# A change to a kernel

A Trainium2 kernel in raw Bass. Each change is traced through the code before it is run; then its result is given, and at the end why.

## The kernel

This version passes the check below. Parts that the changes do not touch are left out, as marked.

~~~python
from contextlib import ExitStack
import concourse.bass as bass
from concourse import mybir
ALU = mybir.AluOpType
ACT = mybir.ActivationFunctionType
AX = mybir.AxisListType
F32 = mybir.dt.float32
F32R = mybir.dt.float32r
BF16 = mybir.dt.bfloat16
U32 = mybir.dt.uint32
I32 = mybir.dt.int32
P = 128
D = 128
NB = 16
S = 512
NT = S // P
TILES = NB * NT
E = 8
TOPA = 2
TOPF = 4
CAP = 256
H = 8
DK = 16
C = 64
# ... lines 25 to 31 left out
ZW = 1024
def bcast(ap, shape):
    return ap.to_broadcast(shape) if hasattr(ap, "to_broadcast") else ap.broadcast_to(shape)
def past(eng, semaphore, value):
    if not isinstance(value, int) or value > 0:
        eng.wait_ge(semaphore, value)
def adaln_block(nc, x, gate_wT, q_w, k_w, v_wT, fmT, norm_c, o_wT, lin0, lin0_b, s1w1, s1b1, s1w2, s1b2, fgateT,
                ew1, ew3, ew2, shw1, shw3, shw2, lin1, lin1_b, s2w1, s2b1, s2w2, s2b2, cT, wmod, out):
    ctx = ExitStack()
    with ctx:
        def sb(name, shape, dt=F32):
            return ctx.enter_context(nc.sbuf_tensor(name, shape, dt))
        def sem(name):
            return ctx.enter_context(nc.semaphore(name))
# ... lines 46 to 51 stand in the diff
        identb = sb("identb", [P, P], BF16)
        headm = sb("headm", [P, P])
        parity = sb("parity", [P, 2])
        causal = sb("causal", [P, C])
        tri = sb("tri", [P, P], BF16)
        ones = sb("ones", [P, P], BF16)
        sel24 = sb("sel24", [3 * E, E, P], BF16)
        eslot = sb("eslot", [P, E])
        erow = sb("erow", [P, NB, E])
        mods = sb("mods", [P, 6, NB])
        gF = sb("gF", [P, E])
        mat = sb("mat", [P, 6, P])
        bias = sb("bias", [P, 6])
# ... lines 65 to 90 stand in the diff
        cT_s = ph.enter_context(nc.sbuf_tensor("cT_s", [P, NB], F32))
        wmod_s = ph.enter_context(nc.sbuf_tensor("wmod_s", [P, 6 * P], F32))
        normc = ph.enter_context(nc.sbuf_tensor("normc", [P, 1], F32))
        sgn = ph.enter_context(nc.sbuf_tensor("sgn", [P, NB], F32))
        xh = ph.enter_context(nc.sbuf_tensor("xh", [P, 2, NT, D], F32))
        hT = ph.enter_context(nc.sbuf_tensor("hT", [P, 2, S], F32))
        q1s = ph.enter_context(nc.sbuf_tensor("q1s", [P, 2, S], F32))
        qT = ph.enter_context(nc.sbuf_tensor("qT", [P, 2, S], F32))
        tw = [ph.enter_context(nc.sbuf_tensor(f"tw{i}", [P, TILES, E], F32)) for i in range(4)]
        ta = [ph.enter_context(nc.sbuf_tensor(f"ta{i}", [P, TILES], F32)) for i in range(3)]
        selp = ph.enter_context(nc.sbuf_tensor("selp", [P, TILES, E], F32))
        selb = ph.enter_context(nc.sbuf_tensor("selb", [P, TILES, E], BF16))
        MASKS = 18
        NW0, NW1 = 7, 1 + 6 + 6 + 8
        EARLY = 2
# ... lines 106 to 110 left out
        s_z = [sem("first_rows_zeroed"), sem("other_rows_zeroed")]
# ... lines 112 to 114 left out
        s_wcopy = sem("folded_copied")
# ... lines 116 to 157 left out
        with nc.Block() as block:
            @block.sync
            def _(sp):
                xv = x.rearrange("b (i p) d -> p (b i) d", p=P)
                q = TILES // 4
                for n in range(4):
                    sp.dma_start(x_all[:, n * q:(n + 1) * q, :], xv[:, n * q:(n + 1) * q, :]).then_inc(s_x[n], 16)
                    if n == 0:
                        for dst, src in ((cT_s[:, :], cT), (wmod_s[:, :], wmod), (q_raw[:, :], q_w),
                                         (fm[:, :, :], fmT.rearrange("f k c -> k f c")), (gA[:, :], gate_wT),
                                         (normc[:, :], norm_c), (kw_raw[:, :, :], k_w.rearrange("e k c -> k e c"))):
                            sp.dma_start(dst, src).then_inc(s_w0, 16)
                zr = CAP * E * ROW // (P * ZW)
                def zero_rows(b):
                    sp.dma_start(hs[b * CAP * E:(b + 1) * CAP * E, :].rearrange("(p r) w -> p (r w)", p=P)
                                 .rearrange("p (r w) -> p r w", w=ZW),
                                 zero[:, :, :].to_broadcast([P, zr, ZW])).then_inc(s_z[b >= EARLY], 16)
                sp.wait_ge(s_zero, 1)
                for b in range(EARLY):
                    zero_rows(b)
                for n, src in enumerate((lin0, s1w1, s1w2, lin1, s2w1, s2w2)):
                    sp.dma_start(mat[:, n, :], src).then_inc(s_w1, 16)
                for n, src in enumerate((lin0_b, s1b1, s1b2, lin1_b, s2b1, s2b2)):
                    sp.dma_start(bias[:, n:n + 1], src).then_inc(s_w1, 16)
                for dst, src in ((oT[:, :], o_wT), (gF[:, :], fgateT), (vT[:, :, :], v_wT.rearrange("e c k -> c e k")),
# ... lines 183 to 186 left out
                                 (w3s[:, E:E + SH, :], shw3.rearrange("d (s h) -> d s h", s=SH)),
                                 (w2s[:, E:E + SH, :], shw2.rearrange("(s h) d -> h s d", s=SH))):
# ... lines 189 to 194 stand in the diff
                with eng.Fori(1, NB // 2 - 1) as ii:
                    for u in range(2):
# ... lines 197 to 200 left out
            def _(pool):
                made = [0]
                def link(ins):
                    made[0] += 1
                    ins.then_inc(s_mask, 1)
                    pool.wait_ge(s_mask, made[0])
                pool.memset(zero[:, :, :], 0.0).then_inc(s_zero, 1)
# ... lines 208 to 230 left out
                link(pool.iota(eslot[:, :], [[-1, E]], base=E, channel_multiplier=0,
                               allow_small_or_imprecise_dtypes=True))
# ... lines 233 to 238 stand in the diff
                act.activation(cT_s[:, :], cT_s[:, :], ACT.Silu).then_inc(s_silu, 1)
                act.wait_ge(s_fold, 1)
                act.activation(q1T[:, :], bank[6][:, 0:P], ACT.Copy).then_inc(s_wcopy, 1)
                act.activation(q2T[:, :], bank[6][:, P:2 * P], ACT.Copy).then_inc(s_wcopy, 1)
                for e in range(E):
                    act.wait_ge(s_fold, 2 + e)
                    act.activation(k1T[:, e, :], bank[e % 4][:, 0:P], ACT.Copy)
                    act.activation(k2T[:, e, :], bank[e % 4][:, P:2 * P], ACT.Copy).then_inc(s_wcopy, 1)
# ... lines 247 to 249 left out
                def step(i, u, at):
# ... lines 251 to 254 left out
                    if at:
                        act.wait_ge(s_hb, i)
                        act.activation(hq[:, bass.ds((i - 1) * NT, NT), 0:D],
                                       bank[6][:, :].rearrange("p (i d) -> p i d", d=D), ACT.Copy).then_inc(s_hqh, 1)
                    if at < NB:
                        act.wait_ge(s_qp, i + 1)
                        past(act, s_qf, i - 1)
                        act.activation(q1s[:, u, :], bank[2 + 2 * u][:, :], ACT.Copy).then_inc(s_q1, 1)
                    if at:
                        act.wait_ge(s_qb, i)
                        act.activation(hq[:, bass.ds((i - 1) * NT, NT), D:ROW],
                                       bank[7][:, :].rearrange("p (i d) -> p i d", d=D), ACT.Copy).then_inc(s_hqq, 1)
# ... lines 267 to 270 left out
            def _(pe):
                pe.wait_ge(s_w0, 16 * NW0)
                pe.wait_ge(s_silu, 1)
                for j in range(6):
                    mm = pe.matmul(bank[7][:, j * NB:(j + 1) * NB], wmod_s[:, j * P:(j + 1) * P], cT_s[:, :],
                                   start=True, stop=True)
                mm.then_inc(s_mod, 1)
                pe.wait_ge(s_bd, 1)
                mm = pe.matmul(bank[6][:, 0:2 * P], q_raw[:, :], fm[:, 0:2, :].rearrange("p f c -> p (f c)"),
                               start=True, stop=True)
                mm.then_inc(s_fold, 1)
                for e in range(E):
                    if e >= 4:
                        pe.wait_ge(s_wcopy, 2 + e - 3)
                    pe.matmul(bank[e % 4][:, 0:2 * P], kw_raw[:, e, :], fm[:, 2:4, :].rearrange("p f c -> p (f c)"),
                              start=True, stop=True).then_inc(s_fold, 1)
                pe.wait_ge(s_wcopy, 2 + E)
                pe.wait_ge(s_mask, MASKS)
                pe.wait_ge(s_mods, 1)
                def step(i, u, at):
                    if at < NB:
                        pe.wait_ge(s_xh, i + 1)
                        past(pe, s_hT, i)
                        for k in range(NT):
                            mm = pe.transpose(bank[0][:, k * P:(k + 1) * P], xh[:, u, k, :], ident[:, :])
                        mm.then_inc(s_xT, 1)
                    if at:
                        past(pe, s_lg, i - 1)
                        for k in range(NT):
                            mm = pe.matmul(bank[1][:, k * E:(k + 1) * E], hT[:, 1 - u, k * P:(k + 1) * P], gA[:, :],
                                           start=True, stop=True)
                        mm.then_inc(s_lgp, 1)
                        past(pe, s_hqh, i - 1)
                        for k in range(NT):
                            mm = pe.transpose(bank[6][:, k * P:(k + 1) * P], hT[:, 1 - u, k * P:(k + 1) * P],
                                              ident[:, :])
                        mm.then_inc(s_hb, 1)
# ... lines 308 to 313 left out
                    if at:
                        pe.wait_ge(s_qf, i)
                        past(pe, s_hqq, i - 1)
                        for k in range(NT):
                            mm = pe.transpose(bank[7][:, k * P:(k + 1) * P], qT[:, 1 - u, k * P:(k + 1) * P],
                                              ident[:, :])
                        mm.then_inc(s_qb, 1)
# ... lines 321 to 327 left out
            def _(dve):
                count = [0]
                def link(ins):
                    count[0] += 1
                    ins.then_inc(s_ch, 1)
                    dve.wait_ge(s_ch, count[0])
                def stats_of(n):
                    q = TILES // 4
                    dve.wait_ge(s_x[n], 16)
                    with dve.Fori(n * q // NT, (n + 1) * q // NT) as tt:
                        for i in range(NT):
                            dve.bn_stats(stats[:, NT * tt + i, :], x_all[:, NT * tt + i, :]).then_inc(s_ch, 1)
# ... lines 340 to 357 left out
                dve.sem_inc(s_mods, 1)
# ... lines 359 to 362 left out
                dve.sem_inc(s_var, 1)
# ... lines 364 to 400 left out
                dve.sem_inc(s_e0, 1)
                link(dve.tensor_tensor(left, one, two, ALU.add))
                link(dve.tensor_copy(selb[:, :, :], left))
                dve.sem_inc(s_selb, 1)
# ... lines 405 to 423 left out
                for s, oh in enumerate((one, two)):
# ... lines 425 to 431 left out
                    link(dve.tensor_reduce(row, prod, AX.X, ALU.add))
                    link(dve.tensor_scalar(idxg[:, :, s], row, 2.0, None, ALU.mult))
                    link(dve.tensor_scalar(kept, kept, -FAR, FAR, ALU.mult, ALU.add))
                    link(dve.tensor_tensor(row, row, kept, ALU.add))
                    link(dve.tensor_copy(idxs[:, :, s], row))
        ph.close()
        ph = ExitStack()
        def tb(name, shape, dt=F32):
            return ph.enter_context(nc.sbuf_tensor(name, shape, dt))
        RING = 4
        AHEAD = 2
# ... lines 443 to 448 stand in the diff
        kr = tb("kr", [P, NCH - 1, P])
        vx = tb("vx", [P, 2, NCH, 4, 2, DK])
# ... lines 451 to 454 left out
        ob = tb("ob", [P, 2, 2, P])
        s_scat = sem("rows_scattered")
# ... lines 457 to 462 stand in the diff
        s_ke = sem("k1_copied")
        s_kf = sem("k_features")
# ... lines 465 to 476 left out
        s_ot = sem("attended_turned")
        s_oe = sem("attended_rows_ready")
# ... lines 479 to 489 stand in the diff
        h2 = tb("h2", [P, S])
        bst = tb("bst", [P, NT, 6])
        mv = tb("mv", [P, NT, 2])
        v4 = tb("v4", [P, NT])
# ... lines 494 to 500 stand in the diff
        s_onc = sem("heads_copied")
        s_y = sem("projected")
        s_yc = sem("gated")
        s_yT = sem("gated_turned")
# ... lines 505 to 507 left out
        s_fT = sem("ff_turned")
# ... lines 509 to 529 left out
        with nc.Block() as block:
            @block.gpsimd
            def _(pool):
# ... lines 533 to 541 left out
                def scatter(b):
                    pool.wait_ge(s_scat, 16 * NT * TOPA * b)
# ... lines 544 to 546 left out
                    pool.drain()
                    for i in range(NT):
                        for s in range(TOPA):
                            k = i * TOPA + s
                            scatter_tile(srow[:, i, :], sidx[:, k:k + 1])
# ... lines 552 to 558 stand in the diff
                        pool.indirect_dma_start(gst[:, k, :], None, halves,
                                                bass.IndirectOffsetOnAxis(gidx[:, k:k + 1], 0),
                                                bounds_check=2 * G * CAP - 1, oob_is_err=False).then_inc(s_g, 16)
                def batch(b, at):
                    if there(at - 3):
                        pool.wait_ge(s_h2, b - 2)
                        pool.tensor_copy(h_all[:, bass.ds((b - 3) * NT, NT), :],
                                         h2[:, :].rearrange("p (i d) -> p i d", d=D)).then_inc(s_hk, 1)
                    if there(at - 1):
# ... lines 568 to 577 stand in the diff
            def _(sp):
                hv = hs.rearrange("(g a p) w -> g p a w", a=2, p=P)
                ov = hs[:, 0:D].rearrange("(g a p) d -> g p a d", a=2, p=P)
                def load(g, slot):
                    sp.dma_start(rows[:, slot, :, :], hv[g]).then_inc(s_ld[slot], 16)
                def batch(b, at):
                    last = at == NB - 1
                    for e in range(E):
                        g = b * E + e
                        if not last or e < E - AHEAD - RING:
                            sp.wait_ge(s_t, g + AHEAD + 1)
                            if e == E - AHEAD - RING:
                                sp.wait_ge(s_scat, 16 * NT * TOPA * (b + 2))
                            load(g + AHEAD + RING, (e + AHEAD) % RING)
                        sp.wait_ge(s_oe, g + 1)
                        sp.dma_start(ov[g], ob[:, e % 2, :, :]).then_inc(s_os[e % 2], 16)
                sp.wait_ge(s_scat, 16 * NT * TOPA)
                for e in range(RING):
                    load(e, e)
                for e in range(AHEAD):
                    sp.wait_ge(s_t, e + 1)
                    load(RING + e, e)
                rounds(sp, batch, NB)
                for i in range(2):
                    sp.wait_ge(s_os[i], 16 * G // 2)
            @block.scalar
# ... lines 604 to 609 stand in the diff
                    for p in (0, 1):
                        r = slice(32 * p, 32 * p + 32)
                        ins = act.activation(qx[r, e % 2, :, p, :],
                                             turned[r, e % RING, 1, :].rearrange("r (n t) -> r n t", t=C), ACT.Copy)
                    ins.then_inc(s_qa, 1)
                def first_k(n):
                    act.wait_ge(s_k, n + 1)
                    past(act, s_kf, n)
                    act.activation(k1s[:, :], bank[5][:, 0:2 * P], ACT.Copy).then_inc(s_ke, 1)
# ... lines 619 to 626 left out
                def keep_k(n):
                    act.wait_ge(s_kt, n + 1)
                    act.activation(kr[:, :, :].rearrange("p n c -> p (n c)"), bank[4][:, 0:3 * P],
                                   ACT.Copy).then_inc(s_kte, 1)
                def keep_outputs(g):
                    act.wait_ge(s_o, g + 1)
                    act.activation(oTs[:, :], bank[7][:, 0:2 * P], ACT.Copy).then_inc(s_oc, 1)
                def output_rows(g, b, e):
                    act.wait_ge(s_ot, g + 1)
                    past(act, s_os[e % 2], 16 * (b * (E // 2) + e // 2))
                    act.activation(ob[:, e % 2, :, :].rearrange("p a c -> p (a c)"), bank[4][:, 0:2 * P],
                                   ACT.Copy).then_inc(s_oe, 1)
                def step(b, e):
                    if e == 0:
                        act.wait_ge(s_onT, b + 1)
                        act.activation(jt[:, :], bank[3][:, :], ACT.Copy).then_inc(s_onc, 1)
# ... lines 643 to 646 left out
                    elif e == 4:
                        act.wait_ge(s_fT, b + 1)
                        act.activation(jt[:, :], bank[3][:, :], ACT.Identity, bias=mods[:, 3, bass.ds(b, 1)],
                                       scale=mods[:, 4, bass.ds(b, 1)]).then_inc(s_fh, 1)
                    elif e == 5:
                        act.wait_ge(s_l0, b + 1)
                        act.activation(jm[:, :], bank[3][:, :], ACT.Identity, bias=bias[:, 0:1]).then_inc(s_l0c, 1)
                    elif e == 6:
                        act.wait_ge(s_w1, b + 1)
                        act.activation(js[:, :], bank[3][:, :], ACT.Silu, bias=bias[:, 1:2]).then_inc(s_sg, 1)
                def batch(b, at):
                    last = at == NB - 1
                    for e in range(E):
# ... lines 660 to 669 left out
                        if follows:
                            act.wait_ge(s_te, g + 2)
# ... lines 672 to 683 left out
                act.wait_ge(s_te, 1)
# ... lines 685 to 689 left out
            def _(pe):
                def turn(n, e, b):
                    pe.wait_ge(s_ld[e % RING], 16 * (b * (E // RING) + e // RING + 1))
                    for part in range(2):
                        for a in range(2):
                            mm = pe.transpose(bank[2][:, part * 2 * P + a * P:part * 2 * P + (a + 1) * P],
                                              rows[:, e % RING, a, part * D:(part + 1) * D], ident[:, :])
# ... lines 697 to 705 stand in the diff
                        for par in range(2):
                            mm = pe.matmul(bank[6][par * C:(par + 1) * C, n * C:(n + 1) * C],
                                           turned[:, e % RING, 0, n * C:(n + 1) * C], vh[:, par], start=True, stop=True)
                    mm.then_inc(s_v, 1)
                def turn_k(n):
                    pe.wait_ge(s_kf, n + 1)
                    past(pe, s_oe, n - 1)
                    for m in range(NCH - 1):
                        mm = pe.transpose(bank[4][:, m * P:(m + 1) * P],
                                          kx[:, m, :, :].rearrange("p r t -> p (r t)"), ident[:, :])
                    mm.then_inc(s_kt, 1)
                def scores(g, e):
# ... lines 718 to 720 left out
                    for n in range(NCH):
                        mm = pe.matmul(bank[n // 2][:, n % 2 * 4 * C:(n % 2 + 1) * 4 * C],
                                       kx[:, n, :, :].rearrange("p r t -> p (r t)"),
                                       qx[:, e % 2, n, :, :].rearrange("p h t -> p (h t)"), start=True, stop=True)
                        if n % 2:
                            mm.then_inc(s_s, 1)
                def states(g, e):
# ... lines 728 to 730 left out
                    for m in range(NCH - 1):
                        mm = pe.matmul(bank[7][:, m * P:(m + 1) * P], kr[:, m, :],
                                       vx[:, e % 2, m, :, :, :].rearrange("p h r d -> p (h r d)"),
                                       start=True, stop=True)
                    mm.then_inc(s_st, 1)
                def attend(g, e):
                    pe.wait_ge(s_a, 2 * (g + 1))
                    pe.wait_ge(s_ste, g + 1)
                    for n in range(1, NCH):
                        pe.matmul(bank[7][:, n * C:(n + 1) * C], st[:, n - 1, :],
                                  turned[:, e % RING, 1, n * C:(n + 1) * C], start=(n == 1), stop=True,
                                  skip_group_check=True)
                    for n in range(NCH):
                        for p in range(4):
                            mm = pe.matmul(bank[7][32 * p:32 * p + 32, n * C:(n + 1) * C],
                                           vx[:, e % 2, n, p, :, :].rearrange("p r d -> p (r d)"),
                                           att[:, n, p, :], start=False, stop=True, skip_group_check=True)
                    mm.then_inc(s_o, 1)
                def turn_outputs(g):
                    pe.wait_ge(s_oc, g + 1)
                    for a in range(2):
                        mm = pe.transpose(bank[4][:, a * P:(a + 1) * P], oTs[:, a * P:(a + 1) * P], ident[:, :])
# ... lines 753 to 773 stand in the diff
                        pe.wait_ge(s_h2, b)
                        for i in range(NT):
                            mm = pe.matmul(bank[3][:, i * E:(i + 1) * E], h2[:, i * P:(i + 1) * P], gF[:, :],
                                           start=True, stop=True)
                        mm.then_inc(s_rl, 1)
# ... lines 779 to 785 stand in the diff
                    elif e == 6 and there(at):
                        pe.wait_ge(s_l0c, b + 1)
                        product(mat[:, 1, :], jm[:, :]).then_inc(s_w1, 1)
                    elif e == 7 and there(at):
                        pe.wait_ge(s_sg, b + 1)
                        product(mat[:, 2, :], jm[:, :]).then_inc(s_w2, 1)
                def batch(b, at):
                    last = at == NB - 1
                    for e in range(E):
                        g = b * E + e
                        follows = not last or e < E - 1
# ... lines 797 to 813 left out
                pe.wait_ge(s_te, 1)
# ... lines 815 to 820 left out
            def _(dve):
                def k_features(n):
                    dve.wait_ge(s_ke, n + 1)
                    for par in range(2):
                        ins = dve.scalar_tensor_tensor(
                            out=kx[:, :, par, :], in0=bank[5][:, 2 * P:4 * P].rearrange("p (n t) -> p n t", t=C),
# ... lines 827 to 832 stand in the diff
                        r = slice(32 * p, 32 * p + 32)
                        ins = dve.tensor_copy(qx[r, e % 2, :, p, :],
                                              turned[r, e % RING, 1, :].rearrange("r (n t) -> r n t", t=C))
# ... lines 836 to 841 left out
                def sum_states(g, step):
# ... lines 843 to 846 left out
                    else:
                        dve.wait_ge(s_stm, 2 * g + step)
                        dve.tensor_tensor(st[:, step, :], st[:, step, :], st[:, step - 1, :],
                                          ALU.add).then_inc(s_stm if step == 1 else s_ste, 1)
# ... lines 851 to 859 left out
                def combine(b, e):
                    def link(ins):
                        combined[0] += 1
                        ins.then_inc(s_cc, 1)
                        dve.wait_ge(s_cc, COMBINE * b + combined[0])
                    gv = gst[:, :, :].rearrange("p (i s) d -> p i s d", s=TOPA)
                    o = gv[:, :, 0, :]
                    if e == 4:
                        combined[0] = 0
                        dve.wait_ge(s_g, 16 * NT * TOPA * (b + 1))
                        w = wslot[:, bass.ds(b * NT, NT), :].rearrange("p i s -> p (i s)").unsqueeze(2)
# ... lines 871 to 891 stand in the diff
                        ins.then_inc(s_nc, 1)
                        dve.wait_ge(s_nc, NORM * b + normed[0])
                    if e == 2 and there(at):
                        normed[0] = 0
                        dve.wait_ge(s_yT, b + 1)
                        xb = x_all[:, bass.ds(b * NT, NT), :]
                        dve.tensor_tensor(xb, bank[3][:, :].rearrange("p (i d) -> p i d", d=D), xb,
                                          ALU.add).then_inc(s_x2, 1)
                        dve.drain()
                        for i in range(NT):
                            dve.bn_stats(bst[:, i, :], x_all[:, b * NT + i, :])
                        dve.drain()
                        for i in range(NT):
                            dve.bn_aggr(mv[:, i, :], bst[:, i, :])
                        dve.drain()
                    elif e == 3:
# ... lines 908 to 911 left out
                        if there(at):
# ... lines 913 to 916 left out
                            for i in range(NT):
                                ins = dve.tensor_scalar(js[:, i * D:(i + 1) * D], x_all[:, b * NT + i, :],
                                                        mv[:, i, 0:1], r4[:, i:i + 1], ALU.subtract, ALU.mult)
                            ins.then_inc(s_fx, 1)
                    elif e == 7 and there(at):
                        dve.wait_ge(s_w2, b + 1)
                        dve.wait_ge(s_sg, b + 1)
                        past(dve, s_hk, b)
                        past(dve, s_rl, b)
                        dve.scalar_tensor_tensor(out=h2[:, :], in0=bank[3][:, :], scalar=bias[:, 2:3], in1=js[:, :],
                                                 op0=ALU.add, op1=ALU.mult).then_inc(s_h2, 1)
                def batch(b, at):
                    last = at == NB - 1
# ... lines 930 to 935 stand in the diff
                            sum_states(g, 1)
                            sum_states(g, 2)
                            if not last or e < E - 1:
# ... lines 939 to 942 left out
                            combine(b - 1, e)
                dve.memset(vx[:, :, :, :, :, :], 0.0)
# ... lines 945 to 959 stand in the diff
        s_c2 = sem("router_chain")
        s_x0 = sem("router_exponent_in")
        s_x1 = sem("router_exponent_out")
        s_wh = sem("high_parts")
        with nc.Block() as block:
            @block.gpsimd
            def _(pool):
                for n, (w, parts) in enumerate(((w1s, w1p), (w3s, w3p), (w2s, w2p))):
                    pool.wait_ge(s_wh, n + 1)
                    pool.tensor_tensor(parts[:, 1, :, :], w[:, :, :], parts[:, 0, :, :], ALU.subtract)
            @block.scalar
            def _(act):
                for w, parts in ((w1s, w1p), (w3s, w3p), (w2s, w2p)):
                    act.activation(parts[:, 0, :, :], w[:, :, :], ACT.Copy).then_inc(s_wh, 1)
# ... lines 974 to 976 left out
            def _(dve):
                count = [0]
                def link(ins):
                    count[0] += 1
                    ins.then_inc(s_c2, 1)
                    dve.wait_ge(s_c2, count[0])
                left, one, t, w = (v[:, :, :] for v in fw)
                m = fa[0][:, :]
                for k in range(TOPF):
                    src = lg[:, :, :] if k == 0 else left
# ... lines 987 to 994 left out
                dve.sem_inc(s_x0, 1)
# ... lines 996 to 1006 left out
        ph = ExitStack()
# ... lines 1008 to 1044 left out
        with nc.Block() as block:
# ... lines 1046 to 1052 left out
            def _(pool):
                def batch(b, u, first):
                    if u == 0:
                        pool.wait_ge(s_wt, b)
                    pool.tensor_copy(wst[:, u, :, :], w24[:, bass.ds(b * NT, NT), :]).then_inc(s_ws, 1)
# ... lines 1058 to 1061 left out
                    pool.drain()
                    pool.tensor_tensor(low, h, high, ALU.subtract).then_inc(s_hl, 1)
                pairs(pool, batch)
            @block.sync
            def _(sp):
                ov = out.rearrange("b (i p) d -> b p i d", p=P)
                def batch(b, u):
                    sp.wait_ge(s_fin, b + 1)
                    sp.dma_start(ov[b], fin[:, u, :, :]).then_inc(s_out[u], 16)
                for u in range(2):
                    sp.sem_inc(s_out[u], 1)
# ... lines 1073 to 1075 left out
                for u in range(2):
                    sp.wait_ge(s_out[u], 1 + 16 * (NB // 2))
            @block.tensor
            def _(pe):
                def turn_weights(b, u, first):
# ... lines 1081 to 1084 left out
                    for i in range(NT):
                        mm = pe.transpose(w_ps[:, i * P:(i + 1) * P], wst[:, u, i, :], identb[:, :])
                    mm.then_inc(s_wt, 1)
                def up(b, u, n, free):
# ... lines 1089 to 1093 left out
                    for ps, w in ((bank[1 + n % 2], w1p), (bank[3 + n % 2], w3p)):
                        for wk, hk in PASSES:
                            mm = pe.matmul(ps[:, :], w[:, wk, n, :], hp[:, u, hk, :], start=(wk + hk == 0),
                                           stop=(hk == 1))
                    if n < E:
                        pe.wait_ge(s_wtc, b + 1)
                        mm = pe.matmul(bank[5 + n % 2][:, :], sel24[:, n, :], wTs[:, u, :], start=True, stop=True)
                    mm.then_inc(s_eg, 1)
                def down(b, n):
                    pe.wait_ge(s_el, NU * b + n + 1)
                    for wk, hk in PASSES:
                        mm = pe.matmul(bank[0][:, :], w2p[:, wk, n, :], epp[:, n % 2, hk, :],
                                       start=(n + wk + hk == 0), stop=(n == NU - 1 and hk == 1))
                    mm.then_inc(s_ey, 1)
                def tail(b, step):
# ... lines 1109 to 1117 left out
                    else:
                        pe.wait_ge(s_t4, b + 1)
                        for i in range(NT):
                            mm = pe.transpose(bank[7][:, i * P:(i + 1) * P], t3[:, i * P:(i + 1) * P], ident[:, :])
# ... lines 1122 to 1266 left out
~~~

## The check

Each version is built for the chip and then run in the instruction-level simulator with its race detector on. The run must end, and the outputs must be finite and agree with the reference within bounds. A version can fail by a data race, a semaphore race, a deadlock, NaN or inf, wrong values, a read of memory that it has not written, or a refusal by the build. The simulator fills memory that was never written with NaN and refuses most reads of bytes that still belong to an earlier tile.

## Change 1, to the kernel above

~~~diff
--- before.py
+++ after.py
@@ -46,6 +46,7 @@
         hs = nc.dram_tensor("routed_rows", [G * CAP, ROW], F32, kind="Internal").ap()
         halves = hs.rearrange("r (k d) -> (r k) d", k=2)
         bank = [ctx.enter_context(nc.psum_tensor(f"bank{i}", [P, 512], F32)) for i in range(8)]
+        PASSES = ((0, 0), (1, 0), (0, 1))
         x_all = sb("x_all", [P, TILES, D])
         hq = sb("hq", [P, TILES, ROW])
         ident = sb("ident", [P, P])
@@ -65,26 +66,26 @@
         w1s = sb("w1s", [P, E + SH, P])
         w3s = sb("w3s", [P, E + SH, P])
         w2s = sb("w2s", [P, E + SH, P])
-        stats = sb("stats", [P, TILES, 6])
-        mean = sb("mean", [P, TILES])
-        rstd = sb("rstd", [P, TILES])
         lg = sb("lg", [P, TILES, E])
         wslot = sb("wslot", [P, TILES, TOPA])
         idxs = sb("idxs", [P, TILES, TOPA], U32)
         idxg = sb("idxg", [P, TILES, TOPA], U32)
-        w24 = sb("w24", [P, TILES, 3 * E], BF16)
         pa = ExitStack()
         def pb(name, shape, dt=F32):
             return pa.enter_context(nc.sbuf_tensor(name, shape, dt))
-        k1T = pb("k1T", [P, E, P])
-        k2T = pb("k2T", [P, E, P])
         q1T = pb("q1T", [P, P])
         q2T = pb("q2T", [P, P])
+        kp = pb("kp", [P, 2, 2, E, P], F32R)
         vT = pb("vT", [P, E, P])
         oT = pb("oT", [P, P])
         gA = pb("gA", [P, E])
-        zero = pb("zero", [P, 1, ZW])
         ph = ExitStack()
+        zero = ph.enter_context(nc.sbuf_tensor("zero", [P, 1, ZW], F32))
+        stats = ph.enter_context(nc.sbuf_tensor("stats", [P, TILES, 6], F32))
+        mean = ph.enter_context(nc.sbuf_tensor("mean", [P, TILES], F32))
+        rstd = ph.enter_context(nc.sbuf_tensor("rstd", [P, TILES], F32))
+        k1T = ph.enter_context(nc.sbuf_tensor("k1T", [P, E, P], F32))
+        k2T = ph.enter_context(nc.sbuf_tensor("k2T", [P, E, P], F32))
         kw_raw = ph.enter_context(nc.sbuf_tensor("kw_raw", [P, E, P], F32))
         q_raw = ph.enter_context(nc.sbuf_tensor("q_raw", [P, P], F32))
         fm = ph.enter_context(nc.sbuf_tensor("fm", [P, 4, P], F32))
@@ -189,6 +190,8 @@
                     sp.dma_start(dst, src).then_inc(s_w1, 16)
                 for b in range(EARLY, NB):
                     zero_rows(b)
+                sp.wait_ge(s_z[0], 16 * EARLY)
+                sp.wait_ge(s_z[1], 16 * (NB - EARLY))
             def steps(eng, step):
                 for i in range(2):
                     step(i, i, i)
@@ -233,6 +236,12 @@
                 link(pool.iota(erow[:, :, :], [[E * CAP, NB], [CAP, E]], base=CAP, channel_multiplier=0,
                                allow_small_or_imprecise_dtypes=True))
                 assert made[0] == MASKS
+                pool.wait_ge(s_wcopy, 2 + E)
+                for m, k in enumerate((k1T, k2T)):
+                    pool.tensor_copy(kp[:, 0, m, :, :], k[:, :, :])
+                pool.drain()
+                for m, k in enumerate((k1T, k2T)):
+                    pool.tensor_tensor(kp[:, 1, m, :, :], k[:, :, :], kp[:, 0, m, :, :], ALU.subtract)
             @block.scalar
             def _(act):
                 act.wait_ge(s_w0, 16 * NW0)
@@ -443,6 +452,7 @@
         srow = tb("srow", [P, NT, ROW])
         sidx = tb("sidx", [P, NT * TOPA], U32)
         rows = tb("rows", [P, RING, 2, ROW])
+        hparts = tb("hparts", [P, 2, 2, 2 * P], F32R)
         turned = tb("turned", [P, RING, 2, 2 * P])
         k1s = tb("k1s", [P, 2 * P])
         kx = tb("kx", [P, NCH, 2, C])
@@ -457,6 +467,7 @@
         s_ld = [sem(f"rows_loaded{i}") for i in range(RING)]
         s_t = sem("rows_turned")
         s_te = sem("turned_copied")
+        s_tl = sem("turned_low_part")
         s_qa = sem("q_split_upper")
         s_qd = sem("q_split_lower")
         s_k = sem("k_products")
@@ -479,11 +490,9 @@
         s_os = [sem("attended_stored0"), sem("attended_stored1")]
         gst = tb("gst", [P, NT * TOPA, D])
         gidx = tb("gidx", [P, NT * TOPA], U32)
-        sqs = tb("sqs", [P, NT, D])
         ss = tb("ss", [P, NT * H])
         rr = tb("rr", [P, NT * H])
         rt = tb("rt", [P, NT * H])
-        on = tb("on", [P, NT, D])
         jt = tb("jt", [P, S])
         jm = tb("jm", [P, S])
         js = tb("js", [P, S])
@@ -494,7 +503,6 @@
         r4 = tb("r4", [P, NT])
         t4 = tb("t4", [P, NT])
         s_g = sem("rows_gathered")
-        s_gm = sem("gathered_weighed")
         s_cc = sem("combine_chain")
         s_on = sem("heads_normalised")
         s_onT = sem("heads_turned")
@@ -552,7 +560,7 @@
                 def gather(b):
                     for i in range(2):
                         pool.wait_ge(s_os[i], 16 * (E // 2) * (b + 1))
-                    past(pool, s_gm, b)
+                    past(pool, s_onT, b)
                     pool.tensor_copy(gidx[:, :], idxg[:, bass.ds(b * NT, NT), :].rearrange("p i s -> p (i s)"))
                     pool.drain()
                     for k in range(NT * TOPA):
@@ -568,10 +576,8 @@
                         gather(b - 1)
                     if there(at + EARLY):
                         scatter(b + EARLY)
-                pool.wait_ge(s_z[0], 16 * EARLY)
                 for b in range(EARLY):
                     scatter_early(b)
-                pool.wait_ge(s_z[1], 16 * (NB - EARLY))
                 rounds(pool, batch, NB + LAG)
                 pool.wait_ge(s_scat, 16 * NT * TOPA * NB)
             @block.sync
@@ -604,6 +610,7 @@
             def _(act):
                 def turn(n, e):
                     act.wait_ge(s_t, n + 1)
+                    act.activation(hparts[:, e % 2, 0, :], bank[2][:, 0:2 * P], ACT.Copy)
                     act.activation(turned[:, e % RING, :, :].rearrange("p a c -> p (a c)"), bank[2][:, :],
                                    ACT.Copy).then_inc(s_te, 1)
                 def split_q(n, e):
@@ -697,9 +704,12 @@
                     mm.then_inc(s_t, 1)
                 def keys(n, e):
                     pe.wait_ge(s_te, n + 1)
-                    hT2 = turned[:, e % RING, 0, :]
-                    pe.matmul(bank[5][:, 0:2 * P], k1T[:, e % E, :], hT2, start=True, stop=True)
-                    pe.matmul(bank[5][:, 2 * P:4 * P], k2T[:, e % E, :], hT2, start=True, stop=True).then_inc(s_k, 1)
+                    pe.wait_ge(s_tl, n + 1)
+                    for m in range(2):
+                        for wk, hk in PASSES:
+                            mm = pe.matmul(bank[5][:, 2 * m * P:2 * (m + 1) * P], kp[:, wk, m, e % E, :],
+                                           hparts[:, e % 2, hk, :], start=(wk + hk == 0), stop=(hk == 1))
+                    mm.then_inc(s_k, 1)
                 def values(n, e):
                     vh = vT[:, e % E, :].rearrange("c (p r d) -> c r p d", r=2, d=DK)
                     for n in range(NCH):
@@ -753,21 +763,23 @@
                     mm.then_inc(s_ot, 1)
                 def turn_job(src):
                     for i in range(NT):
-                        mm = pe.transpose(bank[3][:, i * P:(i + 1) * P], src[:, i * P:(i + 1) * P], ident[:, :])
+                        mm = pe.transpose(bank[3][:, i * P:(i + 1) * P], src[:, i, :], ident[:, :])
                     return mm
+                def by_tile(src):
+                    return src[:, :].rearrange("p (i d) -> p i d", d=D)
                 def product(w, src):
                     return pe.matmul(bank[3][:, :], w, src, start=True, stop=True)
                 def step(b, at, e):
                     if e == 0 and there(at):
                         pe.wait_ge(s_on, b + 1)
                         past(pe, s_h2, b)
-                        turn_job(on[:, :, :].rearrange("p i d -> p (i d)")).then_inc(s_onT, 1)
+                        turn_job(gst[:, :, :].rearrange("p (i s) d -> p s i d", s=TOPA)[:, 1]).then_inc(s_onT, 1)
                     elif e == 1 and there(at):
                         pe.wait_ge(s_onc, b + 1)
                         product(oT[:, :], jt[:, :]).then_inc(s_y, 1)
                     elif e == 2 and there(at):
                         pe.wait_ge(s_yc, b + 1)
-                        turn_job(jm[:, :]).then_inc(s_yT, 1)
+                        turn_job(by_tile(jm)).then_inc(s_yT, 1)
                     elif e == 3 and there(at - 1):
                         if there(at):
                             pe.wait_ge(s_x2, b + 1)
@@ -779,7 +791,7 @@
                     elif e == 4 and there(at):
                         pe.wait_ge(s_fx, b + 1)
                         past(pe, s_rlc, b)
-                        turn_job(js[:, :]).then_inc(s_fT, 1)
+                        turn_job(by_tile(js)).then_inc(s_fT, 1)
                     elif e == 5 and there(at):
                         pe.wait_ge(s_fh, b + 1)
                         product(mat[:, 0, :], jt[:, :]).then_inc(s_l0, 1)
@@ -827,6 +839,10 @@
                             scalar=parity[:, par:par + 1], in1=k1s[:, :].rearrange("p (n t) -> p n t", t=C),
                             op0=ALU.mult, op1=ALU.mult)
                     ins.then_inc(s_kf, 1)
+                def low_h(n, e):
+                    dve.wait_ge(s_te, n + 1)
+                    dve.tensor_tensor(hparts[:, e % 2, 1, :], turned[:, e % RING, 0, :], hparts[:, e % 2, 0, :],
+                                      ALU.subtract).then_inc(s_tl, 1)
                 def split_q(n, e):
                     dve.wait_ge(s_te, n + 1)
                     for p in (2, 3):
@@ -871,21 +887,18 @@
                         link(dve.tensor_tensor(gst[:, :, :], gst[:, :, :], w.to_broadcast([P, NT * TOPA, D]), ALU.mult))
                     elif e == 5:
                         link(dve.tensor_tensor(o, o, gv[:, :, 1, :], ALU.add))
-                        link(dve.tensor_tensor(sqs[:, :, :], o, o, ALU.mult))
+                        link(dve.tensor_tensor(gv[:, :, 1, :], o, o, ALU.mult))
                     elif e == 6:
-                        link(dve.tensor_reduce(ss[:, :], sqs[:, :, :].rearrange("p i (h d) -> p (i h) d", d=DK),
-                                               AX.X, ALU.add))
+                        link(dve.tensor_reduce(ss[:, :].rearrange("p (i h) -> p i h", h=H),
+                                               gv[:, :, 1, :].rearrange("p i (h d) -> p i h d", d=DK), AX.X, ALU.add))
                         link(dve.tensor_scalar(ss[:, :], ss[:, :], 1.0 / DK, EPS, ALU.mult, ALU.add))
                         rsqrt(link, rr[:, :], ss[:, :], rt[:, :])
                         assert combined[0] == COMBINE
                     elif e == 7:
-                        past(dve, s_onT, b)
                         r = rr[:, :].rearrange("p (i h) -> p i h", h=H)
-                        dve.tensor_tensor(on[:, :, :].rearrange("p i (h d) -> p i h d", d=DK),
+                        dve.tensor_tensor(gv[:, :, 1, :].rearrange("p i (h d) -> p i h d", d=DK),
                                           o.rearrange("p i (h d) -> p i h d", d=DK),
                                           r.unsqueeze(3).to_broadcast([P, NT, H, DK]), ALU.mult).then_inc(s_on, 1)
-                        dve.wait_ge(s_on, b + 1)
-                        dve.sem_inc(s_gm, 1)
                 def step(b, at, e):
                     def link(ins):
                         normed[0] += 1
@@ -930,6 +943,8 @@
                     for e in range(E):
                         g = b * E + e
                         if there(at):
+                            if not last or e < E - 1:
+                                low_h(g + 1, e + 1)
                             mask_scores(g, 0)
                             mask_scores(g, 1)
                             sum_states(g, 0)
@@ -945,15 +960,16 @@
                 dve.memset(qx[:, :, :, :, :], 0.0).then_inc(s_vz, 1)
                 dve.wait_ge(s_vz, 1)
                 split_q(0, 0)
+                low_h(0, 0)
                 k_features(0)
                 rounds(dve, batch, NB + LAG)
         ph.close()
         pa.close()
         pf = ExitStack()
+        w24 = pf.enter_context(nc.sbuf_tensor("w24", [P, TILES, 3 * E], BF16))
         w1p = pf.enter_context(nc.sbuf_tensor("w1p", [P, 2, E + SH, P], F32R))
         w3p = pf.enter_context(nc.sbuf_tensor("w3p", [P, 2, E + SH, P], F32R))
         w2p = pf.enter_context(nc.sbuf_tensor("w2p", [P, 2, E + SH, P], F32R))
-        PASSES = ((0, 0), (1, 0), (0, 1))
         ph = ExitStack()
         fw = [tb(f"fw{i}", [P, TILES, E]) for i in range(4)]
         fa = [tb(f"fa{i}", [P, TILES]) for i in range(2)]
~~~

### Trace

1. Hunks in order.
- `PASSES` moves up.
- `stats`, `mean`, `rstd`, `zero`, `k1T`, `k2T` move to the first `ph`; `w24` moves to `pf`; `kp` F32R joins `pa`.
- Sync ends block one with waits on `s_z`.
- Pool fills `kp` after `s_wcopy`.
- `hparts` and `s_tl` are new; `sqs`, `on` and `s_gm` go.
- `gather` waits on `s_onT`; pool's `s_z` waits go.
- Act `turn` writes `hparts` part 0 from bank 2.
- `keys` makes six F32R matmuls into bank 5.
- `turn_job` takes a 3-D source; job e=0 reads `gst`.
- DVE gains `low_h`; `combine` uses the odd half of `gst` as scratch and output.

2. Scope of the moved buffers. `k1T` and `k2T` are written by act in block one and now read only by pool in block one; `keys` reads `kp`, which lives in `pa` until after attention. `zero` is the source of sixteen DMAs. Could one be in flight when `ph` closes? `sp.wait_ge(s_z[0], 16 * EARLY)` asks 32 and `s_z[1]` asks 224. Two and fourteen DMAs give exactly those, so source reads and `hs` writes have landed before block two. That also covers pool's removed waits. `w24` is first seen used in the final phase, inside `pf`; its writer stands in left-out lines, and its `3 * E` shape belongs to the router, whose block comes after `pf` opens. Unprinted uses of `stats`, `mean` and `rstd` after block one cannot be excluded from the page; the second norm uses `bst`, `mv` and `r4`.

3. Pool's `kp`. `s_wcopy` receives 1+1 from q1T and q2T and one per e from k2T: 10 = `2 + E`. Each k1T copy precedes the k2T copy carrying the increment, on act's strict FIFO. Could the wait close a cycle? Pool has already given all 18 mask increments, and act needs only `s_silu`'s input and `s_fold`, from PE, before `s_wcopy` reaches 10. PE's fold part waits on `s_w0`, `s_silu`, `s_bd` and `s_wcopy`, never on work pool does after this point. High part, `pool.drain()`, then low part: every partition stays with its own core, and the drain separates write and read. All operands are SBUF. The low write ends with the block, before any PE read in block two.

4. Space in block one, the phase that grows. Base with SH = 2 assumed: about 125408 bytes. `pa`: 1024 + 16384 + 4096 + 512 + 32 = 22048. `ph`: about 52600. Sum near 200100, against about 208 KiB usable; margin about 12 KiB. Attention changes by +16384 (kp) −8192 −4096 −2048 −3072 +4096 (hparts) −4096 = −1024. The FFN phase keeps `w24` and loses 2 KiB. The value of SH and lines 106-110 are left out, but the margin is wide.

5. `hparts` slot reuse. Act `turn(n)` overwrites slot n%2, read by `low_h(n-2)` and `keys(n-2)`. Sync's `s_t, g + AHEAD + 1` shows `turn(g+2)` belongs to step g, while `keys(g+1)` belongs to step g as well and `keys(0)` to the prologue. PE lines 797-813 are left out, but with that pacing `keys(g)` is issued at step g-1, ahead of `turn(g+2)`. Matmuls complete in program order, so `s_t` at g+3 implies `keys(g)` is done; `keys(g)` had waited `s_tl` g+1, so `low_h(g)` is done too. For n=2: keys(0), then transposes of 2, then act writes slot 0. For n=8: e%2 = 0, and keys(6) is behind it. The `turned` slot at n-4 follows with room.

6. Readiness and counts of `s_tl`. DVE runs `low_h(0,0)` before `k_features(0)`, then `low_h(g+1, e+1)` for g=0..126: 128 increments. `keys(127)` asks 128. At e=7 the call passes e=8: 8%4 = 0, 8%2 = 0, the slots of the next batch's group 0. In the last batch e=7 is skipped. Act writes part 0 first and `turned` second, the increment on the second, so `s_te` covers both.

7. Does `low_h(g+1)` ahead of `mask_scores(g)` stall? It needs `s_te` g+2, thus PE `turn(g+1)` and act `turn(g+1)`, of step g-1 by the pacing above. Nothing in those printed lines needs DVE's step g. Conversely, `keys(g+1)` at PE step g needs DVE to finish step g-1, whose waits (`s_ke`, the e-jobs, `combine`) are met by PE steps up to g-1. First trip: `low_h(1,1)` waits `s_te` 2, from the prologue or act's opening step. No cycle appears, though the exact order inside act's and PE's `batch` is left out.

8. Bank 5 matmuls. Each m has three: start only at (0,0), stop at hk=1. The second group's start clears the bank's bits, but the first group is already complete, so its data stay. Output is 256 fp32 columns, within one bank. Operands are F32R, each written as F32R by act, DVE or pool. The three products drop only low×low. The final phase uses the same split for its weights, but here it is the residual arithmetic, w = high + low, that shows the error to be small.

9. `gst` as output. Combine(b): weigh, add into o, square into the odd half, reduce from it, then e=7 writes the odd half. Each earlier step is linked, and the link count stays COMBINE. The reduce output is [P,4,8], its input [P,4,8,16] with AX.X: shapes agree. PE's view `"p (i s) d -> p s i d"` at 1 gives tiles 2i+1, the same bytes as `gv[:, :, 1, :]`; `src[:, i, :]` is [P,128]. `by_tile` gives the same for `jm` and `js`.

10. Overwriting `gst`. Can `gather(b)` land while batch b-1 is still read? It waits `s_onT` ≥ b: PE transposes of job b-1, which followed `s_on` b, which followed all DVE reads of o and `rr`, and the `s_g` wait. So `gidx` and both halves are free. The removed DVE `past(s_onT)` protected `on`; the gather's own wait now replaces it, since DVE first touches the next contents after `s_g`.

11. Liveness of that wait. `gather(1)` sits in pool batch 2 and needs `s_onT` 1, given at PE batch 2, e=0, from `combine(0,7)` in DVE batch 1. `combine(1,4)` in batch 2 needs that gather, four steps later. Middle and last trips shift alike: gather(15) needs `s_onT` 15, in round 16 at e=0. Pool's `s_h2` wait before it concerns job b-3, finished a round earlier. Scatter(b+2) follows and is first asked for by sync in batch b+1. No cycle.

12. Weighing. No fault follows from the printed lines. The riskiest new access is act's write of `hparts[:, e % 2, 0, :]`, closed by `act.wait_ge(s_t, n + 1)` behind in-order `keys(n-2)`; next is the gather over `gst`, closed by `past(pool, s_onT, b)`. Residual risk lies in left-out batch orders. The forecast is that the version should pass.

Verdict before the run: it passes the check (chance of passing: 82 in 100).

### Result

The version passed the check.

## Why change 1 passed

A near version was refused by the build:

~~~text
AssertionError: ran out of SBUF while allocating tensor sqs (dt.float32[128, 4, 128]); need 2048B, have 1792B (base=227552, top=229344)
  line 1284, in kernel: adaln_block(nc, **args)
  line 492, in adaln_block: sqs = tb("sqs", [P, NT, D])
  line 448, in tb: return ph.enter_context(nc.sbuf_tensor(name, shape, dt))
~~~

From that version to this one (the hunks that bear on the fault; 3 others are left out):

~~~diff
--- before.py
+++ after.py
@@ -67,12 +67,8 @@
         w3s = sb("w3s", [P, E + SH, P])
         w2s = sb("w2s", [P, E + SH, P])
-        stats = sb("stats", [P, TILES, 6])
-        mean = sb("mean", [P, TILES])
-        rstd = sb("rstd", [P, TILES])
         lg = sb("lg", [P, TILES, E])
         wslot = sb("wslot", [P, TILES, TOPA])
         idxs = sb("idxs", [P, TILES, TOPA], U32)
         idxg = sb("idxg", [P, TILES, TOPA], U32)
-        w24 = sb("w24", [P, TILES, 3 * E], BF16)
         pa = ExitStack()
         def pb(name, shape, dt=F32):
@@ -84,6 +80,9 @@
         oT = pb("oT", [P, P])
         gA = pb("gA", [P, E])
-        zero = pb("zero", [P, 1, ZW])
         ph = ExitStack()
+        zero = ph.enter_context(nc.sbuf_tensor("zero", [P, 1, ZW], F32))
+        stats = ph.enter_context(nc.sbuf_tensor("stats", [P, TILES, 6], F32))
+        mean = ph.enter_context(nc.sbuf_tensor("mean", [P, TILES], F32))
+        rstd = ph.enter_context(nc.sbuf_tensor("rstd", [P, TILES], F32))
         k1T = ph.enter_context(nc.sbuf_tensor("k1T", [P, E, P], F32))
         k2T = ph.enter_context(nc.sbuf_tensor("k2T", [P, E, P], F32))
@@ -192,4 +191,6 @@
                 for b in range(EARLY, NB):
                     zero_rows(b)
+                sp.wait_ge(s_z[0], 16 * EARLY)
+                sp.wait_ge(s_z[1], 16 * (NB - EARLY))
             def steps(eng, step):
                 for i in range(2):
@@ -490,9 +491,7 @@
         gst = tb("gst", [P, NT * TOPA, D])
         gidx = tb("gidx", [P, NT * TOPA], U32)
-        sqs = tb("sqs", [P, NT, D])
         ss = tb("ss", [P, NT * H])
         rr = tb("rr", [P, NT * H])
         rt = tb("rt", [P, NT * H])
-        on = tb("on", [P, NT, D])
         jt = tb("jt", [P, S])
         jm = tb("jm", [P, S])
@@ -505,5 +504,4 @@
         t4 = tb("t4", [P, NT])
         s_g = sem("rows_gathered")
-        s_gm = sem("gathered_weighed")
         s_cc = sem("combine_chain")
         s_on = sem("heads_normalised")
@@ -563,5 +561,5 @@
                     for i in range(2):
                         pool.wait_ge(s_os[i], 16 * (E // 2) * (b + 1))
-                    past(pool, s_gm, b)
+                    past(pool, s_onT, b)
                     pool.tensor_copy(gidx[:, :], idxg[:, bass.ds(b * NT, NT), :].rearrange("p i s -> p (i s)"))
                     pool.drain()
@@ -579,8 +577,6 @@
                     if there(at + EARLY):
                         scatter(b + EARLY)
-                pool.wait_ge(s_z[0], 16 * EARLY)
                 for b in range(EARLY):
                     scatter_early(b)
-                pool.wait_ge(s_z[1], 16 * (NB - EARLY))
                 rounds(pool, batch, NB + LAG)
                 pool.wait_ge(s_scat, 16 * NT * TOPA * NB)
@@ -776,5 +774,5 @@
                         pe.wait_ge(s_on, b + 1)
                         past(pe, s_h2, b)
-                        turn_job(on[:, :, :].rearrange("p i d -> p (i d)")).then_inc(s_onT, 1)
+                        turn_job(gst[:, :, :].rearrange("p (i s) d -> p s i d", s=TOPA)[:, 1]).then_inc(s_onT, 1)
                     elif e == 1 and there(at):
                         pe.wait_ge(s_onc, b + 1)
@@ -890,19 +888,16 @@
                     elif e == 5:
                         link(dve.tensor_tensor(o, o, gv[:, :, 1, :], ALU.add))
-                        link(dve.tensor_tensor(sqs[:, :, :], o, o, ALU.mult))
+                        link(dve.tensor_tensor(gv[:, :, 1, :], o, o, ALU.mult))
                     elif e == 6:
-                        link(dve.tensor_reduce(ss[:, :], sqs[:, :, :].rearrange("p i (h d) -> p (i h) d", d=DK),
-                                               AX.X, ALU.add))
+                        link(dve.tensor_reduce(ss[:, :].rearrange("p (i h) -> p i h", h=H),
+                                               gv[:, :, 1, :].rearrange("p i (h d) -> p i h d", d=DK), AX.X, ALU.add))
                         link(dve.tensor_scalar(ss[:, :], ss[:, :], 1.0 / DK, EPS, ALU.mult, ALU.add))
                         rsqrt(link, rr[:, :], ss[:, :], rt[:, :])
                         assert combined[0] == COMBINE
                     elif e == 7:
-                        past(dve, s_onT, b)
                         r = rr[:, :].rearrange("p (i h) -> p i h", h=H)
-                        dve.tensor_tensor(on[:, :, :].rearrange("p i (h d) -> p i h d", d=DK),
+                        dve.tensor_tensor(gv[:, :, 1, :].rearrange("p i (h d) -> p i h d", d=DK),
                                           o.rearrange("p i (h d) -> p i h d", d=DK),
                                           r.unsqueeze(3).to_broadcast([P, NT, H, DK]), ALU.mult).then_inc(s_on, 1)
-                        dve.wait_ge(s_on, b + 1)
-                        dve.sem_inc(s_gm, 1)
                 def step(b, at, e):
                     def link(ins):
@@ -972,4 +967,5 @@
         pa.close()
         pf = ExitStack()
+        w24 = pf.enter_context(nc.sbuf_tensor("w24", [P, TILES, 3 * E], BF16))
         w1p = pf.enter_context(nc.sbuf_tensor("w1p", [P, 2, E + SH, P], F32R))
         w3p = pf.enter_context(nc.sbuf_tensor("w3p", [P, 2, E + SH, P], F32R))
~~~

The tightest place is SBUF in the attention phase. `kp` adds 16384 bytes and `hparts` 4096. The near version kept `zero`, `stats`, `mean`, `rstd` and `w24` alive there, and the build stopped at `sqs = tb("sqs", [P, NT, D])`: "need 2048B, have 1792B (base=227552, top=229344)". The rule comes from that message: an allocation must fit below the top.

Moving `zero` (4096), `stats`, `mean`, `rstd` (2048 together) and `w24` (3072) out lowers that base by 9216, to 218336. The printed tensors from `ss` to `t4` need 8752, ending at 227088 before padding. With `sqs` and `on` kept they would end at 231184, so both savings are needed.

The savings create lifetime risks. `zero` now closes with `ph`, and `sp.wait_ge(s_z[0], 16 * EARLY)` and `sp.wait_ge(s_z[1], 16 * (NB - EARLY))` ask 32 and 224, the full counts of 2 and 14 DMAs. The DMA page says only the full count means landed. The odd half of `gst` is now scratch and PE's source; `past(pool, s_onT, b)` holds the next gather until the transposes of job b-1 are complete, and each reuse inside `combine` stands behind `link`. No run shows these waits removed (not run).

On a chip. No chip run of this version is shown, and a pass in the simulator leaves that open.

The trace in hindsight. The forecast was right. Step 4 decided the space question: its attention change of −1024 recounts exactly, while the near version's change is +12288. It totalled only block one, though, and did not see that attention stands about 2 KiB below the top. Steps 2, 9, 10 and 11 close the lifetime of `zero` and the reuse of `gst`. Step 4's conclusion that block one fits still holds. Steps 5 and 7 rest on PE and act batch orders in left-out lines; step 4 assumes SH = 2; step 2 leaves open unprinted uses of `stats`, `mean`, `rstd` and the writer of `w24`. The pass settles these doubts for the simulator's run only.

To carry over. When split operands enlarge a phase near the SBUF top, total that phase, and for each buffer retired early or reused to pay for them, find the wait, drain or block end that covers its last compute read, and the wait that covers a sync DMA's read.
